# A change to a kernel

A Trainium2 kernel in Tile for eight cores. Each change is traced through the code before it is run; then its result is given, and at the end why.

## The inputs

From the reference program:

~~~python
kernel_name = 'mk_hybrid_d1_jaxref_r8_004daf'
~~~

The reference program's inputs, by name, type and shape, before any split over the cores:

~~~text
L0_attn_a_x: bfloat16 [4, 1024, 256]
L0_attn_a_w_qkv: bfloat16 [256, 768]
L0_attn_a_w_out: bfloat16 [256, 256]
L0_attn_a_ln_scale: bfloat16 [16]
L0_attn_a_ln_bias: bfloat16 [16]
L0_attn_b_delta: bfloat16 [256, 16, 1]
L0_attn_b_alpha: bfloat16 [256, 16, 1]
L0_attn_b_beta: bfloat16 [256, 16, 1]
L0_attn_b_gamma: bfloat16 [256, 16]
L0_ffn_gate_w: bfloat16 [16, 256]
L0_ffn_w1: bfloat16 [16, 352, 256]
L0_ffn_w2: bfloat16 [16, 256, 176]
L0_ffn_shared_w1: bfloat16 [704, 256]
L0_ffn_shared_w2: bfloat16 [256, 352]
~~~

## The kernel

This version passes the check below.

~~~python
import ml_dtypes
import numpy as np
import concourse.bass as bass
import concourse.tile as tile
from concourse import mybir
F32 = mybir.dt.float32
BF16 = mybir.dt.bfloat16
ACT = mybir.ActivationFunctionType
ALU = mybir.AluOpType
AX = mybir.AxisListType
GROUPS = [list(range(8))]
EPS = 1e-5
def input_shard_spec():
    return {}
def _tables():
    i = np.arange(128)
    ident = np.eye(128)
    same = (i[:, None] // 16) == (i[None, :] // 16)
    cen = ident - same / 16.0
    blk = same / 16.0
    hsel = ((i[:, None] // 16) == np.arange(8)[None, :]) / 16.0
    rep = (i[:, None] == (i[None, :] % 16)).astype(np.float64)
    even = ((i // 16) % 2 == 0).astype(np.float64)[:, None]
    tri = (i[None, :] >= i[:, None]).astype(np.float64)
    small = np.concatenate([ident, cen, blk, rep, even, 1 - even, hsel, tri], axis=1)
    inv = 1.0 / 10000.0 ** (np.arange(0, 16, 2, dtype=np.float32) / np.float32(16))
    ang = np.arange(1024, dtype=np.float32)[None, :] * inv[i % 8][:, None].astype(np.float32)
    sign = np.where((i % 16) < 8, -1.0, 1.0)[:, None]
    rope = np.concatenate([np.cos(ang), np.sin(ang) * sign], axis=1)
    return small.astype(ml_dtypes.bfloat16), rope.astype(ml_dtypes.bfloat16)
def kernel(tc: tile.TileContext, ins: dict, outs: list) -> None:
    nc = tc.nc
    x_in = ins["L0_attn_a_x"]
    wqkv = ins["L0_attn_a_w_qkv"]
    wout_in = ins["L0_attn_a_w_out"]
    out = outs[0]
    small_np, rope_np = _tables()
    small_d = nc.inline_tensor(small_np, name="tbl_small")
    rope_d = nc.inline_tensor(rope_np, name="tbl_rope")
    pid = nc.sync.partition_id()
    bat = pid % 4
    hf = pid // 4
    from contextlib import ExitStack
    with ExitStack() as st:
        cst = st.enter_context(tc.tile_pool(name="cst", bufs=1))
        wk = st.enter_context(tc.tile_pool(name="wk", bufs=2))
        pl = st.enter_context(tc.tile_pool(name="pl", bufs=4))
        ps = st.enter_context(tc.tile_pool(name="ps", bufs=1, space=bass.MemoryType.PSUM))
        dr = st.enter_context(tc.tile_pool(name="dr", bufs=1, space=bass.MemoryType.DRAM))
        def psum(tag, shape, dt=F32):
            return ps.tile(shape, dt, tag=tag, bufs={"s": 2, "f": 1, "o": 2}[tag], name="ps_" + tag)
        NOSYNC = mybir.DependencyInfo(mybir.DependencyClass.NoSync, mybir.DependencyReason.DATA)
        def behind(inst, earlier):
            tc.add_manual_dep(inst.ins, earlier.ins.name, NOSYNC, reason="issue order")
            return inst
        last = {}
        xb = cst.tile([128, 8, 256], BF16, name="xb")
        xv = x_in.rearrange("b (t p) d -> b p t d", p=128)
        for h in range(2):
            nc.sync.dma_start(
                out=xb[:, 4 * h : 4 * h + 4, :],
                in_=xv[bass.ds(bat, 1), :, 4 * h : 4 * h + 4, :].rearrange("o p t d -> (o p) t d"),
            )
            if h == 0:
                wsl = cst.tile([128, 2, 3, 128], BF16, name="wsl")
                wv = wqkv.rearrange("(k p) (s f c) -> f k p s c", p=128, s=3, f=2)
                for k in range(2):
                    nc.sync.dma_start(
                        out=wsl[:, k, :, :],
                        in_=wv[bass.ds(hf, 1), k, :, :, :].rearrange("o p s c -> (o p) s c"),
                    )
        small = cst.tile([128, 650], BF16, name="small")
        nc.scalar.dma_start(out=small[:], in_=small_d[:, :])
        rope = cst.tile([128, 2, 1024], BF16, name="rope")
        rv_ = rope_d[:, :].rearrange("p (s n) -> p s n", s=2)
        for c in range(2):
            nc.scalar.dma_start(out=rope[:, :, 512 * c : 512 * c + 512], in_=rv_[:, :, 512 * c : 512 * c + 512])
        ident, cen, blk, rep = (small[:, 128 * j : 128 * j + 128] for j in range(4))
        hsel = small[:, 514:522]
        tri = small[:, 522:650]
        lnp = cst.tile([128, 2], BF16, name="lnp")
        nc.vector.memset(lnp[:], 0.0)
        nc.gpsimd.dma_start(out=lnp[0:16, 0:1], in_=ins["L0_attn_a_ln_scale"][:].unsqueeze(1))
        nc.gpsimd.dma_start(out=lnp[0:16, 1:2], in_=ins["L0_attn_a_ln_bias"][:].unsqueeze(1))
        epst = cst.tile([128, 1], F32, name="epst")
        nc.vector.memset(epst[:], EPS)
        mhalf = cst.tile([128, 2], F32, name="mhalf")
        nc.vector.memset(mhalf[:], -0.5)
        nc.scalar.preload_act_table(ACT.Sqrt)
        w1 = ins["L0_ffn_w1"].rearrange("e o h -> (e o) h")
        w1T = cst.tile([128, 2, 5632], BF16, name="w1T")
        sw1T = cst.tile([128, 2, 704], BF16, name="sw1T")
        gwT = cst.tile([128, 2, 16], BF16, name="gwT")
        w2f = wk.tile([128, 16, 2, 176], BF16, name="w2f", tag="wide", bufs=2)
        w2n = wk.tile([128, 2, 22, 128], BF16, name="w2n", tag="wide", bufs=2)
        w2T = cst.tile([128, 22, 256], BF16, name="w2T")
        sw2f = cst.tile([128, 2, 384], BF16, name="sw2f")
        sw2T = cst.tile([128, 3, 256], BF16, name="sw2T")
        w1R = cst.tile([128, 2, 2, 6, 128], BF16, name="w1R")
        wout = cst.tile([128, 2, 256], BF16, name="wout")
        xres = cst.tile([128, 2, 2, 256], BF16, name="xres")
        dab = cst.tile([128, 2, 4, 16], BF16, name="dab")
        def load_weights():
            nc.gpsimd.memset(sw2f[:, :, 352:384], 0.0)
            nc.sync.dma_start_transpose(out=gwT[:], in_=ins["L0_ffn_gate_w"][:, :])
            nc.sync.dma_start_transpose(out=sw1T[:], in_=ins["L0_ffn_shared_w1"][:, :])
            nc.sync.dma_start(out=w2f[:], in_=ins["L0_ffn_w2"].rearrange("e (p k) i -> p e k i", k=2))
            nc.sync.dma_start(
                out=sw2f[:, :, 0:352], in_=ins["L0_ffn_shared_w2"].rearrange("(p k) i -> p k i", k=2)
            )
            for q in range(4):
                nc.sync.dma_start_transpose(
                    out=w1T[:, :, 1408 * q : 1408 * q + 1408], in_=w1[1408 * q : 1408 * q + 1408, :]
                )
            for k in range(2):
                nc.gpsimd.tensor_copy(out=w2n[:, k, 0:16, :], in_=w2f[:, :, k, 0:128])
                for kk in range(2):
                    nc.gpsimd.tensor_copy(
                        out=w2n[:, k, 16 + 3 * kk : 19 + 3 * kk, :].rearrange("p s (e j) -> p s e j", e=8),
                        in_=w2f[:, 8 * kk : 8 * kk + 8, k, 128:176].rearrange("p e (s j) -> p s e j", s=3),
                    )
            for k in range(2):
                nc.sync.dma_start_transpose(
                    out=sw2T[:, :, 128 * k : 128 * k + 128], in_=sw2f[:, k, :]
                )
                nc.sync.dma_start_transpose(
                    out=w2T[:, :, 128 * k : 128 * k + 128],
                    in_=w2n[:, k, :, :].rearrange("p t c -> p (t c)"),
                )
            for a in range(2):
                for tt in range(2):
                    for bb in range(2):
                        nc.sync.dma_start(
                            out=xres[64 * bb : 64 * bb + 64, a, tt, :],
                            in_=x_in[2 * tt + bb, bass.ds(pid * 64 + 512 * a, 64), :],
                        )
            nc.sync.dma_start(out=wout[:], in_=wout_in.rearrange("(k p) e -> p k e", p=128))
            for j, nm in enumerate(("delta", "alpha", "beta")):
                nc.sync.dma_start(
                    out=dab[:, :, j, :], in_=ins["L0_attn_b_" + nm].rearrange("(k p) n o -> p k (n o)", p=128)
                )
            nc.sync.dma_start(
                out=dab[:, :, 3, :], in_=ins["L0_attn_b_gamma"].rearrange("(k p) n -> p k n", p=128)
            )
        def load_weights2():
            w1Tv = w1T[:].rearrange("p k (e o) -> p k e o", e=16)
            for k in range(2):
                for g in range(2):
                    for kk in range(2):
                        o = 176 * g + 128
                        behind(nc.gpsimd.tensor_copy(
                            out=w1R[:, k, g, 3 * kk : 3 * kk + 3, :].rearrange("p s (e j) -> p s e j", e=8),
                            in_=w1Tv[:, k, 8 * kk : 8 * kk + 8, o : o + 48].rearrange("p e (s j) -> p s e j", s=3),
                        ), last["sq1"])
                        yield
        def transposes_done():
            for d, src in (
                (0, w1T[:, 0, 0:5632:1408]), (4, w2T[:, 21, 0:256:128]), (6, sw2T[:, 2, 0:256:128]),
                (8, sw1T[:, 0, 0:1]), (9, gwT[:, 0, 0:1]),
            ):
                n = src.shape[1]
                behind(nc.gpsimd.tensor_copy(out=recv[0][:, 0, d : d + n], in_=src), last["sq1"])
        dg = cst.tile([128, 4, 2, 128], BF16, name="dg")
        def conv_kernel():
            sg2 = cst.tile([128, 2, 2, 16], F32, name="sg2")
            behind(nc.scalar.activation(out=sg2[:], in_=dab[:, :, 0:2, :], func=ACT.Tanh, scale=0.5), last["sil"])
            nc.gpsimd.tensor_scalar(out=sg2[:], in0=sg2[:], scalar1=0.5, scalar2=0.5, op0=ALU.mult, op1=ALU.add)
            pp = cst.tile([128, 2, 16], F32, name="pp")
            qq = cst.tile([128, 2, 16], F32, name="qq")
            ww = cst.tile([128, 4, 2, 16], F32, name="ww")
            nc.gpsimd.tensor_mul(out=pp[:], in0=sg2[:, :, 0, :], in1=sg2[:, :, 1, :])
            nc.gpsimd.tensor_scalar(out=qq[:], in0=pp[:], scalar1=-1.0, scalar2=1.0, op0=ALU.mult, op1=ALU.add)
            nc.gpsimd.tensor_mul(out=pp[:], in0=pp[:], in1=dab[:, :, 2, :])
            nc.gpsimd.tensor_mul(out=pp[:], in0=pp[:], in1=dab[:, :, 3, :])
            nc.gpsimd.tensor_scalar(out=ww[:, 0], in0=pp[:], scalar1=0.25, scalar2=None, op0=ALU.mult)
            for s in range(1, 4):
                nc.gpsimd.tensor_mul(out=ww[:, s], in0=ww[:, s - 1], in1=qq[:])
            yield
            kc = cst.tile([128, 4, 2], F32, name="kc")
            behind(nc.vector.reduce_sum(out=kc[:], in_=ww[:], axis=AX.X), last["up"])
            for s in range(4):
                for k in range(2):
                    nc.gpsimd.tensor_mul(
                        out=dg[:, s, k, :], in0=ident, in1=kc[:, s, k : k + 1].to_broadcast([128, 128])
                    )
        warm = cst.tile([128, 512], BF16, name="warm")
        wsw = cst.tile([128, 2, 2, 128], BF16, name="wsw")
        gb = cst.tile([128, 2], F32, name="gb")
        ceng = cst.tile([128, 128], BF16, name="ceng")
        xn = xb
        hmask = cst.tile([128, 8], F32, name="hmask")
        nc.vector.tensor_scalar(out=hmask[:], in0=hsel, scalar1=16.0, scalar2=None, op0=ALU.mult)
        xnT = cst.tile([128, 2, 1024], BF16, name="xnT")
        kT = cst.tile([128, 1024], BF16, name="kT")
        qT = cst.tile([128, 8, 1024], BF16, name="qT")
        vv = cst.tile([128, 8, 8, 17], BF16, name="vv")
        def prep_small():
            for k in range(2):
                sv = wsl[:, k, 0:2, :].rearrange("p s (h t j) -> p (s h) t j", t=2, j=8)
                dv = wsw[:, k, :, :].rearrange("p s (h t j) -> p (s h) t j", t=2, j=8)
                for t in range(2):
                    nc.gpsimd.tensor_copy(out=dv[:, :, t, :], in_=sv[:, :, 1 - t, :])
            nc.vector.memset(warm[:], 0.0)
            wp = psum("f", [128, 512])
            for _ in range(18):
                nc.tensor.matmul(wp[:], lhsT=warm[:, 0:128], rhs=warm[:], start=True, stop=True)
            lnb = cst.tile([128, 128], BF16, name="lnb")
            nc.gpsimd.tensor_copy(out=lnb[:], in_=lnp[:, 0:1].to_broadcast([128, 128]))
            gbp = psum("o", [128, 130])
            nc.tensor.matmul(gbp[:, 0:128], lhsT=lnb[:], rhs=rep, start=True, stop=True)
            nc.tensor.matmul(gbp[:, 128:130], lhsT=rep, rhs=lnp[:], start=True, stop=True)
            nc.scalar.copy(out=gb[:], in_=gbp[:, 128:130])
            nc.vector.tensor_mul(out=ceng[:], in0=gbp[:, 0:128], in1=cen)
        wrk = [cst.tile([128, 4, 8], F32, name=f"wrk{c}") for c in range(2)]
        qf, sq, pcs, pgs, t12s = {}, {}, {}, {}, {}
        def ln_in(c):
            mv = cst.tile([128, 4, 2], F32, name=f"mvA{c}")
            sd = cst.tile([128, 4], F32, name=f"sdA{c}")
            nb = cst.tile([128, 4], F32, name=f"nbA{c}")
            for t in range(4):
                bs = pl.tile([128, 6], F32, name="bs")
                st_ = nc.vector.bn_stats(out=bs[:], in_=xb[:, 4 * c + t, :])
                if c == 1:
                    behind(st_, last["xnT0"])
                last["stat"] = nc.vector.bn_aggr(out=mv[:, t, :], in_=bs[:])
            nc.scalar.activation(out=sd[:], in_=mv[:, :, 1], func=ACT.Sqrt, bias=epst[:])
            yield
            nc.vector.reciprocal(out=sd[:], in_=sd[:])
            if c == 0:
                nc.vector.scalar_tensor_tensor(
                    out=nb[:], in0=mv[:, :, 0], scalar=-1.0, in1=sd[:], op0=ALU.mult, op1=ALU.mult
                )
            for t in range(4):
                xt_ = xb[:, 4 * c + t, :]
                if c == 0 and t == 3:
                    nc.scalar.activation(
                        out=xt_, in_=xt_, func=ACT.Identity, scale=sd[:, t : t + 1], bias=nb[:, t : t + 1]
                    )
                else:
                    nc.vector.tensor_scalar(
                        out=xt_, in0=xt_, scalar1=mv[:, t, 0:1], scalar2=sd[:, t : t + 1],
                        op0=ALU.subtract, op1=ALU.mult,
                    )
        def tr_in(c):
            pt = psum("s" if c else "o", [128, 2, 512], BF16)
            for k in range(2):
                for t in range(4):
                    nc.tensor.transpose(
                        pt[:, k, 128 * t : 128 * t + 128], xn[:, 4 * c + t, 128 * k : 128 * k + 128], ident
                    )
            nc.scalar.copy(out=xnT[:, 0, 512 * c : 512 * c + 512], in_=pt[:, 0])
            last[f"xnT{c}"] = nc.vector.tensor_copy(out=xnT[:, 1, 512 * c : 512 * c + 512], in_=pt[:, 1])
        def proj(c, s):
            cs = slice(512 * c, 512 * c + 512)
            pab = psum("s" if c == 0 else "f", [128, 2, 512])
            for w, W in enumerate((wsl, wsw)):
                for k in range(2):
                    nc.tensor.matmul(pab[:, w, :], lhsT=W[:, k, s, :], rhs=xnT[:, k, cs], start=k == 0, stop=k == 1)
            t12 = wk.tile([128, 2, 512], BF16, name="t12")
            mul = nc.vector.tensor_mul(out=t12[:], in0=pab[:], in1=rope[:, :, cs])
            if c == 0 and s == 0:
                behind(mul, last["stat"])
            t12s[c, s] = t12
        def center(c, s, part):
            t12 = t12s[c, s]
            if (c, s) not in pcs:
                if c == 0 and s == 0:
                    pcs[c, s], pgs[c, s] = psum("s", [128, 512])[:], psum("f", [128, 512])[:]
                elif c == 0:
                    pcs[c, s], pgs[c, s] = psum("o", [128, 512])[:], psum("o", [128, 512])[:]
                else:
                    pcg = psum("f", [128, 2, 512])
                    pcs[c, s], pgs[c, s] = pcg[:, 0, :], pcg[:, 1, :]
            o_, m_ = (pcs[c, s], cen) if part == 0 else (pgs[c, s], ceng[:])
            nc.tensor.matmul(o_, lhsT=m_, rhs=t12[:, 0], start=True, stop=False)
            nc.tensor.matmul(o_, lhsT=m_, rhs=t12[:, 1], start=False, stop=True)
            if part == 0:
                sq[c, s] = wk.tile([128, 512], BF16, name="sq")
                nc.scalar.activation(out=sq[c, s][:], in_=o_, func=ACT.Square)
        def scale_qk(c, s):
            cs = slice(512 * c, 512 * c + 512)
            pc, q_ = pcs[c, s], sq[c, s]
            nc.tensor.matmul(pc, lhsT=blk, rhs=q_[:], start=True, stop=True)
            sig = wk.tile([128, 512], F32, name="sig")
            last[f"sqrt{c}"] = nc.scalar.activation(out=sig[:], in_=pc, func=ACT.Sqrt, bias=epst[:])
            if s == 1:
                dst = kT[:, cs]
            else:
                qfull = wk.tile([128, 512], BF16, name="qf")
                dst = qfull[:]
            nc.vector.scalar_tensor_tensor(
                out=dst, in0=sig[:], scalar=gb[:, 1:2], in1=pgs[c, s], op0=ALU.mult, op1=ALU.add
            )
            if s == 0:
                qf[c] = qfull
        def key_scale(c):
            hs = psum("o", [128, 32])
            for t in range(4):
                nc.tensor.matmul(
                    hs[:, 8 * t : 8 * t + 8], lhsT=sq[c, 1][:, 128 * t : 128 * t + 128], rhs=hsel,
                    start=True, stop=True,
                )
            wf = wrk[c][:].rearrange("p t h -> p (t h)")
            add_ = nc.vector.tensor_scalar(out=wf, in0=hs[:], scalar1=EPS, scalar2=None, op0=ALU.add)
            if c == 0:
                behind(add_, last["mask"])
            nc.vector.tensor_mul(out=wf, in0=wf, in1=wf)
            nc.vector.reciprocal(out=wf, in_=wf)
        def heads(c, G):
            for h in range(G, 8, 2):
                last["mask"] = nc.vector.tensor_scalar(
                    out=qT[:, h, 512 * c : 512 * c + 512], in0=qf[c][:], scalar1=hmask[:, h : h + 1],
                    scalar2=None, op0=ALU.mult,
                )
        def values(c):
            pv = psum("o", [128, 4, 8, 16])
            for t in range(4):
                for k in range(2):
                    nc.tensor.matmul(
                        pv[:, t].rearrange("p h d -> p (h d)"),
                        lhsT=xnT[:, k, 512 * c + 128 * t : 512 * c + 128 * t + 128],
                        rhs=wsl[:, k, 2, :], start=k == 0, stop=k == 1,
                    )
            nc.vector.tensor_mul(
                out=vv[:, 4 * c : 4 * c + 4, :, 0:16], in0=pv[:],
                in1=wrk[c][:].unsqueeze(3).to_broadcast([128, 4, 8, 16]),
            )
            nc.gpsimd.tensor_copy(out=vv[:, 4 * c : 4 * c + 4, :, 16], in_=wrk[c][:])
        def keep_warm(tag, n):
            wp = psum(tag, [128, 512])
            for _ in range(n):
                nc.tensor.matmul(wp[:], lhsT=warm[:, 0:128], rhs=warm[:], start=True, stop=True)
        def phase_a0():
            run(ln_in(0))
            tr_in(0)
            keep_warm("f", 4)
            ln1 = ln_in(1)
            run(ln1, 1)
            proj(0, 1)
            proj(0, 0)
            run(ln1)
            keep_warm("f", 3)
            center(0, 1, 0)
            center(0, 1, 1)
            center(0, 0, 0)
            scale_qk(0, 1)
            center(0, 0, 1)
            scale_qk(0, 0)
            heads(0, 0)
            tr_in(1)
            key_scale(0)
            keep_warm("s", 3)
        def phase_a1():
            proj(1, 0)
            yield
            values(0)
            with tc.high_priority():
                proj(1, 1)
            yield
            heads(0, 1)
            with tc.high_priority():
                center(1, 0, 1)
                center(1, 0, 0)
            yield
            scale_qk(1, 0)
            yield
            center(1, 1, 1)
            center(1, 1, 0)
            heads(1, 0)
            yield
            scale_qk(1, 1)
            key_scale(1)
            heads(1, 1)
            yield
            values(1)
            yield
        recv = [cst.tile([128, 8, 64], BF16, name=f"recv{a}") for a in range(2)]
        aosrc = [cst.tile([128, 512], BF16, name=f"aosrc{a}") for a in range(2)]
        recvF = [cst.tile([128, 8, 256], BF16, name=f"recvF{t}") for t in range(2)]
        fsrc = [cst.tile([128, 2, 256], BF16, name=f"fsrc{a}") for a in range(2)]
        ORDER = [[0, 1, 3, 2], [0, 1, 2, 5, 3, 6, 4, 7]]
        def attention():
            ao, av = {}, {}
            pend, late = [], []
            def flush(p):
                P, a, G, m, qs, step = p
                if (a, G) not in av:
                    av[a, G] = psum("o", [128, 4, 4, 17])
                acc = av[a, G]
                for j in range(qs // 128, 4):
                    for r in range(4):
                        nc.tensor.matmul(
                            acc[:, j, r, :],
                            lhsT=P[:, r, 128 * j - qs : 128 * j - qs + 128],
                            rhs=vv[:, m, 2 * r + G, :],
                            start=(step == 0 and j == 0 and r == 0), stop=(step == 4 * a + 3), skip_group_check=True,
                        )
                if step == 4 * a + 3:
                    with tc.high_priority():
                        if G == 0:
                            ao[a] = wk.tile([128, 4, 8, 16], BF16, name="ao")
                        rd = wk.tile([128, 4, 4, 1], F32, name="rd")
                        nc.vector.reciprocal(out=rd[:], in_=acc[:, :, :, 16:17])
                        nc.vector.tensor_mul(
                            out=ao[a][:].rearrange("p j (r g) d -> p j r g d", g=2)[:, :, :, G, :],
                            in0=acc[:, :, :, 0:16], in1=rd[:].to_broadcast([128, 4, 4, 16]),
                        )
                    if G == 1:
                        late.append(a)
            def finish(a):
                with tc.high_priority():
                    pt = psum("o", [128, 512], BF16)
                    for j in range(4):
                        nc.tensor.transpose(
                            pt[:, 128 * j : 128 * j + 128], ao[a][:, j, :, :].rearrange("p h d -> p (h d)"), ident
                        )
                    nc.scalar.copy(out=aosrc[a][:], in_=pt[:])
                    alltoall(a)
            for a in range(2):
                for G in range(2):
                    for step, m in enumerate(ORDER[a]):
                        qs = max(0, 128 * m - 512 * a)
                        N = 512 - qs
                        P = wk.tile([128, 4, 512], BF16, name="P", bufs=4)
                        sqb = wk.tile([128, 4, 512], BF16, name="sqb", bufs=3)
                        W = 4 if N <= 256 else 2
                        for h in range(4 // W):
                            sc = psum("s", [128, W, 1024 // W])
                            for i in range(W):
                                nc.tensor.matmul(
                                    sc[:, i, 0:N],
                                    lhsT=kT[:, 128 * m : 128 * m + 128],
                                    rhs=qT[:, 2 * (W * h + i) + G, 512 * a + qs : 512 * a + 512],
                                    start=True, stop=True,
                                )
                            nc.scalar.activation(
                                out=sqb[:, W * h : W * h + W, 0:N], in_=sc[:, :, 0:N], func=ACT.Square
                            )
                        v = 3 if a == 1 or m == 0 else 2
                        nc.vector.tensor_mul(out=P[:, 0:v, 0:N], in0=sqb[:, 0:v, 0:N], in1=sqb[:, 0:v, 0:N])
                        last[f"sq{a}"] = nc.gpsimd.tensor_mul(
                            out=P[:, v:4, 0:N], in0=sqb[:, v:4, 0:N], in1=sqb[:, v:4, 0:N]
                        )
                        if m >= 4 * a:
                            nc.vector.tensor_mul(
                                out=P[:, 0:v, 0:128], in0=P[:, 0:v, 0:128],
                                in1=tri.unsqueeze(1).to_broadcast([128, v, 128]),
                            )
                            last[f"sq{a}"] = nc.gpsimd.affine_select(
                                out=P[:, v:4, 0:128], in_=P[:, v:4, 0:128], pattern=[[0, 4 - v], [1, 128]],
                                compare_op=ALU.is_ge, fill=0.0, base=0, channel_multiplier=-1,
                            )
                        if late:
                            finish(late.pop(0))
                        pend.append((P, a, G, m, qs, step))
                        while len(pend) > 3 or (a == 1 and G == 0 and step == 1 and pend[0][1] == 0):
                            flush(pend.pop(0))
                        yield
            while pend:
                flush(pend.pop(0))
                yield
            finish(late.pop(0))
        def alltoall(a, between=lambda: None):
            with tc.collective(replica_groups=GROUPS, shared_outs=[recv[a][:]], sems=1) as cc:
                (sem,) = cc.sems
                inc = cc.remote_dma_broadcast_einops(
                    recv[a][:], aosrc[a][:], remote_sem=sem, rearrange="R p (S i) -> S p R i"
                )
                between()
                cc.wait_inc(sem, inc, acquire=[recv[a][:]])
        xt = [[cst.tile([128, 2, 256], F32, name=f"x{n}_{a}") for n in range(3)] for a in range(2)]
        def layernorm2(src, dst):
            mv = wk.tile([128, 2, 2], F32, name="mv")
            rs = wk.tile([128, 2], F32, name="rs")
            for t in range(2):
                bs = pl.tile([128, 6], F32, name="bs")
                nc.vector.bn_stats(out=bs[:], in_=src[:, t, :])
                last["prio"] = nc.vector.bn_aggr(out=mv[:, t, :], in_=bs[:])
            nc.gpsimd.tensor_scalar(out=rs[:], in0=mv[:, :, 1], scalar1=EPS, scalar2=None, op0=ALU.add)
            nc.gpsimd.tensor_tensor(out=rs[:], in0=rs[:], in1=mhalf[:], op=ALU.pow)
            yield
            for t in range(2):
                ap = nc.vector.tensor_scalar(
                    out=dst[:, t, :], in0=src[:, t, :], scalar1=mv[:, t, 0:1], scalar2=rs[:, t : t + 1],
                    op0=ALU.subtract, op1=ALU.mult,
                )
                if "up" in last:
                    behind(ap, last["up"])
                last["prio"] = ap
        def transpose_tokens(xnn, dst, tag):
            pt = psum(tag, [128, 2, 2, 128], BF16)
            for tt in range(2):
                for k in range(2):
                    nc.tensor.transpose(pt[:, k, tt, :], xnn[:, tt, 128 * k : 128 * k + 128], ident)
            nc.scalar.copy(out=dst, in_=pt[:].rearrange("p k t c -> p k (t c)"))
        def outproj(a, tag):
            rv = recv[a][:].rearrange("p (h b) i -> p h (b i)", h=2)
            po = psum(tag, [128, 2, 256])
            for tt in range(2):
                for k in range(2):
                    nc.tensor.matmul(
                        po[:, tt, :], lhsT=rv[:, k, 128 * tt : 128 * tt + 128], rhs=wout[:, k, :],
                        start=k == 0, stop=k == 1,
                    )
            last["prio"] = nc.vector.tensor_add(out=xt[a][0][:], in0=po[:], in1=xres[:, a])
        def ffn_prep(a, n, x, tag, res):
            xnn = wk.tile([128, 2, 256], BF16, name="xnn")
            yield from layernorm2(x, xnn)
            xT = wk.tile([128, 2, 256], BF16, name="xT")
            yield
            transpose_tokens(xnn, xT[:], tag)
            res.append(xT)
            yield
            lg = psum(tag, [128, 2, 16])
            for tt in range(2):
                for k in range(2):
                    nc.tensor.matmul(
                        lg[:, tt, :], lhsT=xT[:, k, 128 * tt : 128 * tt + 128], rhs=gwT[:, k, :],
                        start=k == 0, stop=k == 1,
                    )
            cw = wk.tile([128, 2, 16], BF16, name="cw")
            l = wk.tile([128, 2, 16], F32, name="l")
            d = wk.tile([128, 2, 16], F32, name="d")
            m8 = wk.tile([128, 2, 8], F32, name="m8")
            th = wk.tile([128, 2, 16], F32, name="th")
            den = wk.tile([128, 2, 16], F32, name="den")
            ex = wk.tile([128, 2, 16], F32, name="ex")
            tot = wk.tile([128, 2, 1], F32, name="tot")
            mk = wk.tile([128, 2, 16], F32, name="mk")
            nc.scalar.copy(out=l[:], in_=lg[:])
            for tt in range(2):
                nc.vector.max(out=m8[:, tt, :], in_=l[:, tt, :])
            nc.gpsimd.tensor_sub(out=d[:], in0=l[:], in1=m8[:, :, 0:1].to_broadcast([128, 2, 16]))
            nc.scalar.activation(out=th[:], in_=d[:], func=ACT.Tanh, scale=0.5)
            nc.vector.tensor_tensor(
                out=mk[:], in0=l[:], in1=m8[:, :, 5:6].to_broadcast([128, 2, 16]), op=ALU.is_ge
            )
            nc.gpsimd.tensor_scalar(out=den[:], in0=th[:], scalar1=-1.0, scalar2=1.0, op0=ALU.mult, op1=ALU.add)
            nc.vector.reciprocal(out=den[:], in_=den[:])
            nc.vector.scalar_tensor_tensor(
                out=ex[:], in0=th[:], scalar=1.0, in1=den[:], op0=ALU.add, op1=ALU.mult
            )
            nc.vector.reduce_sum(out=tot[:], in_=ex[:], axis=AX.X)
            nc.gpsimd.tensor_mul(out=ex[:], in0=ex[:], in1=mk[:])
            nc.vector.reciprocal(out=tot[:], in_=tot[:])
            nc.gpsimd.tensor_mul(out=cw[:], in0=ex[:], in1=tot[:].to_broadcast([128, 2, 16]))
            yield
            pt = psum(tag, [16, 2, 128], BF16)
            for tt in range(2):
                nc.tensor.transpose(pt[:, tt, :], cw[:, tt, :], ident)
            ct = wk.tile([16, 256], BF16, name="ct")
            nc.scalar.copy(out=ct[:], in_=pt[:].rearrange("p t c -> p (t c)"))
            ctd = dr.tile([16, 256], BF16, name=f"ctd{a}{n}")
            nc.sync.dma_start(out=ctd[:], in_=ct[:])
            cbm = wk.tile([128, 16, 256], BF16, name="cbm", tag="wide", bufs=2)
            for q in range(2):
                nc.sync.dma_start(
                    out=cbm[:, 8 * q : 8 * q + 8, :],
                    in_=ctd[8 * q : 8 * q + 8, :].rearrange("e t -> (e t)").partition_broadcast(128).rearrange("p (e t) -> p e t", e=8),
                )
            cbr = wk.tile([128, 2, 256], BF16, name="cbr")
            for e8 in range(8):
                nc.sync.dma_start(
                    out=cbr[16 * e8 : 16 * e8 + 16, :, :],
                    in_=ctd[:].rearrange("(k e) t -> e k t", k=2)[e8, :, :].partition_broadcast(16),
                )
            res += [cbm, cbr]
            yield
        PAIRS = [[("s", 0), ("s", 1)]] + [[("m", 2 * e), ("m", 2 * e + 1)] for e in range(8)]
        PAIRS += [[("r", 2 * k), ("r", 2 * k + 1)] for k in range(3)] + [[("s", 2)]]
        def ffn(a, prep, x, dst, tags, hold, alt=False, tail=None):
            xT = prep[0]
            oacc = {}
            pend, second = [], []
            left = [26, 26]
            pairs = PAIRS[1:-1] + PAIRS[:1] + PAIRS[-1:] if hold < 9 else PAIRS
            def acc(tt):
                if tail:
                    if tt not in oacc:
                        oacc[tt] = psum("o", [128, 256])
                    return oacc[tt][:]
                if not oacc:
                    oacc[0] = psum("o", [128, 2, 256])
                return oacc[0][:, tt, :]
            def down(p, tts=(0, 1)):
                pair, ac, _ = p
                for i, (kind, k) in enumerate(pair):
                    R = 96 if (kind, k) == ("s", 2) else 128
                    w2 = sw2T[0:R, k, :] if kind == "s" else w2T[:, k if kind == "m" else 16 + k, :]
                    for tt in tts:
                        nc.tensor.matmul(
                            acc(tt), lhsT=ac[0:R, i, 128 * tt : 128 * tt + 128], rhs=w2,
                            start=(left[tt] == 26 and (tail is not None or tt == 0)), stop=(left[tt] == 1),
                            skip_group_check=True,
                        )
                        left[tt] -= 1
            def hp(v):
                return v.rearrange("p t (c k) -> p t k c", k=2)
            def add(t0, t1):
                src = oacc[t0][:].unsqueeze(1) if tail else oacc[0][:]
                nc.vector.tensor_add(
                    out=hp(dst[:, t0:t1]), in0=src.rearrange("p t (k c) -> p t k c", k=2), in1=hp(x[:, t0:t1])
                )
            todo, done_at, flip, cms = [], {}, iter(range(99)), {}
            def combine(pair, ac, _, idx=99):
                eng = nc.gpsimd if alt and next(flip) % 3 == 1 else nc.vector
                cbm, cbr = prep[1:]
                kind, k = pair[0]
                if kind == "m":
                    cb = cbm[:, k : k + 2, :]
                elif k == 2:
                    cb = cbr[:]
                else:
                    cb = cbr[:, k // 3 : k // 3 + 1, :].to_broadcast([128, 2, 256])
                cm = eng.tensor_mul(out=ac[:], in0=ac[:], in1=cb)
                if eng is nc.vector:
                    behind(cm, last["up"])
                    behind(cm, last["prio"])
                    cms[idx] = cm
            for idx, pair in enumerate(pairs):
                n = len(pair)
                R = 96 if n == 1 else 128
                tags.append(tags.pop(0))
                gu = psum(tags[-1], [128, 2, 2, 256])
                for i, (kind, k) in enumerate(pair):
                    for g in range(2):
                        for kk in range(2):
                            if kind == "s":
                                w = sw1T[:, kk, 352 * g + 128 * k : 352 * g + 128 * k + R]
                            elif kind == "m":
                                w = w1T[:, kk, 352 * k + 176 * g : 352 * k + 176 * g + 128]
                            else:
                                w = w1R[:, kk, g, k, :]
                            nc.tensor.matmul(
                                gu[0:R, i, g, :], lhsT=w, rhs=xT[:, kk, :], start=kk == 0, stop=kk == 1
                            )
                sg = wk.tile([128, 2, 256], BF16, name="sg", bufs=3)
                last["sil"] = nc.scalar.activation(out=sg[0:R, 0:n], in_=gu[0:R, 0:n, 0, :], func=ACT.Silu)
                ac = wk.tile([128, 2, 256], BF16, name="ac", bufs=11)
                last["up"] = nc.vector.tensor_mul(out=ac[0:R, 0:n], in0=gu[0:R, 0:n, 1, :], in1=sg[0:R, 0:n])
                if idx - 2 in cms:
                    behind(last["up"], cms[idx - 2])
                kind, k = pair[0]
                pend.append((pair, ac, idx))
                done_at[idx] = idx + 1
                if pair[0][0] != "s":
                    todo.append((pair, ac, idx))
                    done_at[idx] = 99
                for _ in range(2):
                    if todo and idx >= hold:
                        done_at[todo[0][2]] = idx + 1
                        combine(*todo.pop(0), idx)
                    if pend and idx > done_at[pend[0][2]]:
                        p = pend.pop(0)
                        if tail and p[2] >= 4:
                            down(p, (0,))
                            second.append(p)
                        else:
                            down(p)
                yield
            while todo:
                combine(*todo.pop(0))
            if not tail:
                while pend:
                    down(pend.pop(0))
                    yield
                add(0, 2)
                return
            while pend:
                second.append(pend.pop(0))
                down(second[-1], (0,))
            with tc.high_priority():
                add(0, 1)
                tail(0)
            for p in second:
                down(p, (1,))
            with tc.high_priority():
                add(1, 2)
                tail(1)
        def conv(a, x, dst, tag):
            xnn = wk.tile([128, 2, 256], BF16, name="xnn")
            yield from layernorm2(x, xnn)
            xp = wk.tile([128, 2, 448], BF16, name="xp")
            nc.gpsimd.memset(xp[:, :, 0:192], 0.0)
            yield
            transpose_tokens(xnn, xp[:, :, 192:448], tag)
            yield
            pc = psum(tag, [128, 2, 256])
            for tt in range(2):
                smax = 2 * tt + 1
                for k in range(2):
                    for s in range(smax + 1):
                        o = (2 * tt - s + 3) * 64
                        nc.tensor.matmul(
                            pc[:, tt, 128 * k : 128 * k + 128], lhsT=xp[:, k, o : o + 128], rhs=dg[:, s, k, :],
                            start=s == 0, stop=s == smax,
                        )
            sl = wk.tile([128, 2, 256], BF16, name="sl", bufs=1)
            nc.scalar.activation(out=sl[:], in_=pc[:], func=ACT.Silu)
            nc.vector.tensor_add(out=dst, in0=sl[:], in1=x)
        def gather(a, tt):
            with tc.collective(replica_groups=GROUPS, shared_outs=[recvF[tt][:]], sems=1) as cc:
                (sem,) = cc.sems
                inc = cc.remote_dma_broadcast_einops(
                    recvF[tt][:], fsrc[a][:, tt, :], remote_sem=sem, repeat="R p c -> S p R c"
                )
                cc.wait_inc(sem, inc, acquire=[recvF[tt][:]])
            for bb in range(2):
                nc.sync.dma_start(
                    out=out[2 * tt + bb, 512 * a : 512 * a + 512, :].rearrange("(r i) d -> i r d", i=64),
                    in_=recvF[tt][64 * bb : 64 * bb + 64, :, :],
                )
        def run(gen, n=None):
            k = 0
            while n is None or k < n:
                if next(gen, "end") == "end":
                    return False
                k += 1
            return True
        def prep_stage(a, n, tag, res):
            if n == 0:
                with tc.high_priority():
                    outproj(a, tag)
                gens = [ffn_prep(a, n, xt[a][0][:], tag, res)]
            else:
                gens = [conv(a, xt[a][1][:], xt[a][2][:], tag), ffn_prep(a, n, xt[a][2][:], tag, res)]
            for g in gens:
                more = True
                while more:
                    with tc.high_priority():
                        more = next(g, "end") != "end"
                    if more:
                        yield
        def weave(main, side, gaps):
            for g in gaps:
                run(main, g)
                run(side, 1)
        PEQ = {mybir.EngineType.PE}
        load_weights()
        with tc.manual_schedule(engines=PEQ):
            prep_small()
            phase_a0()
            at = attention()
            a1 = phase_a1()
            weave(at, a1, (0, 1, 1, 1, 2, 1, 1))
            behind(nc.scalar.preload_act_table(ACT.Silu), last["sqrt1"])
            run(at, 3)
            transposes_done()
            w1r = load_weights2()
            weave(at, w1r, (2, 1))
            r10, r11, r20, r21 = [], [], [], []
            p10 = prep_stage(0, 0, "f", r10)
            run(at, 1)
            run(p10, 1)
            weave(at, w1r, (1,))
            run(p10, 1)
            weave(at, w1r, (1, 1))
            run(p10, 1)
            weave(at, w1r, (1,))
            run(p10, 1)
            tg = ["f"]
            f10 = ffn(0, r10, xt[0][0][:], xt[0][1][:], tg, 5)
            run(f10, 1)
            weave(at, w1r, (1, 1))
            run(f10, 1)
            run(at, 1)
            run(p10)
            run(at, 1)
            run(f10, 1)
            run(at, 2)
            tg[:] = ["s", "f", "s"]
            run(f10, 1)
            while run(at, 1):
                run(f10, 1)
            run(w1r)
            ck = conv_kernel()
            run(ck, 1)
            p11 = prep_stage(1, 0, "o", r11)
            weave(f10, p11, (2, 1, 3))
            run(ck)
            run(f10)
            f11 = ffn(1, r11, xt[1][0][:], xt[1][1][:], ["s", "f", "s"], 9, True)
            weave(f11, p11, (1,))
            p20 = prep_stage(0, 1, "o", r20)
            weave(f11, p20, (0, 1, 2))
            weave(f11, p11, (2,))
            weave(f11, p20, (1, 1, 3, 1))
            run(f11)
            f20 = ffn(0, r20, xt[0][2][:], fsrc[0][:], ["s", "f", "s"], 6, True)
            weave(f20, p20, (1,))
            p21 = prep_stage(1, 1, "o", r21)
            weave(f20, p21, (0, 1, 3, 1, 1, 3, 1))
            run(f20)
            f21 = ffn(
                1, r21, xt[1][2][:], fsrc[1][:], ["s", "f", "s"], 6, True, tail=lambda tt: gather(1, tt)
            )
            weave(f21, p21, (1,))
            with tc.high_priority():
                gather(0, 0)
                gather(0, 1)
            run(f21)
~~~

## The check

Each version is built for the chip and then run in the instruction-level simulator with its race detector on. The run must end, and the outputs must be finite and agree with the reference within bounds. A version can fail by a data race, a semaphore race, a deadlock, NaN or inf, wrong values, a read of memory that it has not written, or a refusal by the build. The simulator fills memory that was never written with NaN and refuses most reads of bytes that still belong to an earlier tile. Tile gives a tile its slot at its first write; tiles of one tag take their slots in the order in which the code first writes them, while other ready work may be reordered; a deadlock over slots is found when the kernel is built. The race detector takes semaphore waits and drains, with what follows from them, as order. Queue order serves between TensorE's matmuls and transposes, except in the row-tile case below; on another engine it does not order a compute instruction's write after an earlier compute instruction's read, whatever the distance. It also counts as data races, when nothing orders them, two engines on one PSUM bank and 32-partition quadrant, reads included; two matmuls from different row tiles of one tiling mode into one bank and quadrant; and two Pool instructions in which different Q7 cores both read or both write the same 16 partitions, the cores being counted from each operand's start partition. A wait on an engine's compute instruction covers its earlier compute instructions. Most reads of SBUF or PSUM bytes last written under another tensor's name are refused, padding included.

## Change 1, to the kernel above

~~~diff
--- before.py
+++ after.py
@@ -634,6 +634,8 @@
                             nc.tensor.matmul(
                                 gu[0:R, i, g, :], lhsT=w, rhs=xT[:, kk, :], start=kk == 0, stop=kk == 1
                             )
+                    if i == 0 and len(tags) == 1:
+                        yield
                 sg = wk.tile([128, 2, 256], BF16, name="sg", bufs=3)
                 last["sil"] = nc.scalar.activation(out=sg[0:R, 0:n], in_=gu[0:R, 0:n, 0, :], func=ACT.Silu)
                 ac = wk.tile([128, 2, 256], BF16, name="ac", bufs=11)
@@ -760,14 +762,12 @@
             run(p10, 1)
             tg = ["f"]
             f10 = ffn(0, r10, xt[0][0][:], xt[0][1][:], tg, 5)
-            run(f10, 1)
-            weave(at, w1r, (1, 1))
-            run(f10, 1)
-            run(at, 1)
-            run(p10)
-            run(at, 1)
-            run(f10, 1)
-            run(at, 2)
+            for step in range(6):
+                run(at, 1)
+                run(w1r, 1)
+                run(f10, 1)
+                if step == 3:
+                    run(p10)
             tg[:] = ["s", "f", "s"]
             run(f10, 1)
             while run(at, 1):
~~~

### Trace

1. The hunks, in order.
   - Hunk 1, in `ffn`: after the `for g` loop, inside `for i`, `if i == 0 and len(tags) == 1: yield`. It touches no new tile. It splits the eight matmuls per pair into `gu` (tag taken from `tags`) into two groups of four.
   - Hunk 2, main schedule: the sequence f10, at, w1r, at, w1r, f10, at, p10, at, f10, at 2 becomes a six-trip loop of `at`, `w1r`, `f10`, with all of `p10` drained after trip 3. It affects the TensorE order of tags "f", "s", "o", the Pool copies into `w1R`, and the point where `r10` gets `cbm` and `cbr`.

2. Where the new yield lands. The `if` has the indentation of `for g`, so it runs once per `i`, after that `i`'s four matmuls. For f10, `hold` is 5, so `pairs = PAIRS[1:-1] + ...` starts with ("m",0),("m",1). Every early pair has two members, so i=0 is always followed by i=1. `tg = ["f"]` has length 1, and `tags.append(tags.pop(0))` keeps it so. Each pair now takes two `next` calls: one for the i=0 half, one for the i=1 half with Silu and the multiply. All other `ffn` calls pass `["s", "f", "s"]`, length 3, so the branch never fires there.

3. Trips by hand.
   - Trip 0: f10 takes `gu` of pair 0 in "f" and writes i=0.
   - Trip 1: it writes i=1, then `sil`, `up` and the closing yield.
   - Trip 2: half of pair 1.
   - Trip 3: the rest of pair 1, then `run(p10)`.
   - Trip 4: half of pair 2.
   - Trip 5: the rest of pair 2.

   After that `tg[:] = ["s", "f", "s"]` and `run(f10, 1)` starts pair 3, which reads the new length 3 and does not split. The replaced code also had three pairs in this stretch and one after it. The counts agree.

4. Does anyone take the single "f" slot while `gu` is half written? "f" has one buffer of two banks ([128,2,2,256] F32 is 4 KiB per partition). A second "f" tile first written on TensorE between the halves would wait for a release that follows later TensorE work: a build deadlock, since TensorE is in `manual_schedule`. The "f" users alive here are f10 and p10 (`prep_stage(0, 0, "f", r10)`).
   - The four earlier `run(p10, 1)` calls reach, in turn: `outproj` plus the first half of `layernorm2`; normalising; `transpose_tokens` with `res.append(xT)`; `lg` and `cw`.
   - What remains is `pt = psum(tag, [16, 2, 128], BF16)` and the DMAs.
   - That tile comes only at the end of trip 3, when pair 1 is whole and its `last["up"]` already emitted.

   The pt transposes wait for that DVE multiply, which needs only the finished `gu`, `sg` and an `ac` slot (11 buffers). Pair 2's `gu` then waits for the ACT copy into `ct`, which needs only pt and its SBUF slot. No wait points forward on TensorE.

5. What else runs between the halves? `at` writes `sc` in "s" and `flush` writes `acc` in "o"; `finish` uses "o". Neither takes "f". The "s" tiles are released by ACT Square, which depends on nothing in f10's second half. `w1r` is Pool only. The half-held slot blocks nothing.

6. PSUM flags. Per (i, g) the group is `start=kk == 0, stop=kk == 1`, and both kk precede the yield. i=0 fills the first 2 KiB bank, i=1 the second. The Trainium skill's PSUM page says a first matmul clears the written bits of its whole bank and quadrants; inserted matmuls go to other tiles, hence other banks, so no open sum in `gu` loses its bits. Silu and the multiply are traced after both halves and read the same tile, so Tile puts waits on them: no bank collision.

7. Does f10 start with its operands ready? `xT = prep[0]` runs at the first `next`, in trip 0, after the third p10 stage appended `xT`. `cbm, cbr = prep[1:]` runs in `combine`, first reached at idx 5. p10 is drained in trip 3, at idx 1. Both lists are full in time.

8. The `at` count. Before the loop: 7 + 3 + 3 + 1 + 1 + 2 + 1 = 18 steps. Total iteration yields: 8 for a=0 and 16 for a=1, so 24. Six trips reach 24, as 2+1+1+2 did. The `while run(at, 1)` loop then yields three times for the remaining flushes, and f10 takes idx 4, 5, 6 as before. The first `down` needs idx above 6, so f10's "o" accumulator is still opened after attention has finished. Unaltered.

9. The `w1r` count. The generator yields 8 times; 2 + 1 + 2 + 1 = 6 were taken. Trips 0 and 1 take the last two, behind the `sq1` of steps 19 and 20, exactly as the removed `weave(at, w1r, (1, 1))` did. In trip 2 it ends; later `next(gen, "end")` calls return "end" harmlessly. `w1R` is written completely before any "r" pair reads it.

10. Manual edges. For idx below 5, `cms` is empty, so `if idx - 2 in cms` adds nothing. `layernorm2` of p10 ran before "up" existed. `w1r` edges name an already traced Pool instruction. `conv_kernel` finds "sil" and "up" set. Each edge points from a later to an earlier instruction of the same engine, so no cycle forms.

11. Shared SBUF tags. `sg` (3 buffers) and `ac` (11) are first written after the second half, in pair order. Seven `ac` tiles exist by idx 6, unaltered. `cbm` in "wide" reuses the slot of `w2f` or `w2n`, whose readers are Pool copies and transposes traced in `load_weights`; the later position of `run(p10)` only delays that. No new name and no new operand appears.

12. Weighing. The change only permutes whole tile accesses and leaves semaphores to Tile. The riskiest point is the half-filled `gu` in the one-buffer "f" tag against p10's `pt`; `if step == 3: run(p10)` falls after an even number of f10 calls, and closes it. The forecast is a pass with unaltered values.

Verdict before the run: it passes the check (chance of passing: 94 in 100).

### Result

The version passed the check.

## Why change 1 passed

A near version deadlocked:

~~~text
concourse.bass_interp.DeadlockException: Deadlock detected!
Tile ps_f_1035 (needed by I-1036, InstMatmult from kernel.py::550) is waiting for a slot of tag 'f' of pool 'ps' (bufs=1); all of that tag's slots are held by ps_f_1030.
If the tiles on a line above must be live at the same time, raise bufs= for their tag or give some of them another tag.
Core 0, ins I-1037, InstMatmult from kernel.py::550 deadlocked waiting for instruction I-1036, InstMatmult from kernel.py::550 to start in instruction I-1037
Core 0, ins I-1039, InstTensorCopy from kernel.py::552 deadlocked waiting for instruction I-1037, InstMatmult from kernel.py::550 to complete in instruction I-1039
[cut]
~~~

From that version to this one:

~~~diff
--- before.py
+++ after.py
@@ -635,5 +635,5 @@
                                 gu[0:R, i, g, :], lhsT=w, rhs=xT[:, kk, :], start=kk == 0, stop=kk == 1
                             )
-                    if i == 0 and tags[0] == tags[-1]:
+                    if i == 0 and len(tags) == 1:
                         yield
                 sg = wk.tile([128, 2, 256], BF16, name="sg", bufs=3)
@@ -767,5 +767,5 @@
                 run(w1r, 1)
                 run(f10, 1)
-                if step == 2:
+                if step == 3:
                     run(p10)
             tg[:] = ["s", "f", "s"]
~~~

The passing code could most easily have broken at the half-written `gu` of f10. In that stretch `tg = ["f"]`, and tag "f" has one buffer. The new `yield` stops after i=0, so the tile still owes four matmuls before Silu and the `last["up"]` multiply can release it. The remainder of p10 begins with `pt = psum(tag, [16, 2, 128], BF16)`, also tag "f". `if step == 3:` places `run(p10)` after four f10 calls, two per pair, so pair 1 is whole and its readers are already emitted.

With `if step == 2:` three calls have run and pair 1 is half done. The message reports ps_f_1035 waiting for the slot held by ps_f_1030. Counted back from the `gu` matmul, which the first diff puts at line 634, line 550 is the `pt` transpose and line 552 the copy into `ct`; so I-1036 and I-1037 are the two transposes and I-1039 the copy. The last tile of tag "f" first written before `pt` is pair 1's `gu`, so it is the holder; the four numbers 1031 to 1034 fit its first four matmuls. Its remaining matmuls stand behind those transposes in the hand-ordered TensorE stream (`engines=PEQ`), so the slot can never be freed.

The deciding rule comes from the check's text and the message: a tile takes its slot at first write, and a one-buffer tag must be released before its next tile. While `tg` is `["f"]`, both forms of the yield condition are true at i=0, so the step number decides. The other differing line takes effect only with `["s", "f", "s"]`, where the near version's form is true at every third pair; the message reports nothing from there.

The trace in hindsight. The forecast was right. Step 4 decided it, with the trip table of step 3: p10's only remaining "f" tile is `pt`, and it comes when pair 1 is whole. Step 12 names the same line. Recounted: 18 attention steps before the loop, 24 in all; 6 of 8 `w1r` yields taken before it; four f10 calls by the end of trip 3. The pass settles the doubts about the deadlock and the values of this version in the simulator; a run on a chip is not run.

To carry over. When a yield splits the writing of a one-buffer PSUM tile in a hand-ordered TensorE stream, count the generator calls up to every other first write of that tag and check that none falls between the halves.
